# A change to a kernel

A Trainium2 kernel in raw Bass. Each change is traced through the code before it is run; then its result is given, and at the end why.

## The inputs

From the reference program:

~~~python
kernel_name = 'mk_adaln_attn_ffn_d1_seqx_r8_6bf23b'
~~~

The reference program's inputs, by name, type and shape:

~~~text
x: float32 [2, 512, 128]
cond_8: float32 [2, 8]
L0_cond_W_up: float32 [8, 256, 128]
L0_cond_b_up: float32 [8, 256]
L0_cond_W_gate: float32 [8, 256, 128]
L0_cond_b_gate: float32 [8, 256]
L0_cond_W_down: float32 [8, 128, 256]
L0_cond_b_down: float32 [8, 128]
L0_attn_Wq: float32 [128, 128]
L0_attn_bq: float32 [128]
L0_attn_Wk: float32 [128, 128]
L0_attn_bk: float32 [128]
L0_attn_Wv: float32 [128, 128]
L0_attn_bv: float32 [128]
L0_attn_Wo: float32 [128, 128]
L0_attn_bo: float32 [128]
L0_attn_conv_w: float32 [16, 16, 3]
L0_attn_conv_b: float32 [16]
L0_cond2_W_base: float32 [128, 128]
L0_cond2_b_base: float32 [128]
L0_cond2_As: float32 [8, 16, 128]
L0_cond2_Bs: float32 [8, 128, 16]
L0_ffn_wg: float32 [128, 8]
L0_ffn_w1: float32 [8, 128, 512]
L0_ffn_b1: float32 [8, 512]
L0_ffn_w2: float32 [8, 512, 128]
L0_ffn_b2: float32 [8, 128]
~~~

## The kernel

This version passes the check below. Parts that the changes do not touch are left out, as marked.

~~~python
import numpy as np
import concourse.bass as bass
from concourse import mybir
from contextlib import ExitStack
B, S, C = 2, 512, 128
H, DH, TAPS = 16, 8, 3
E, HE, HID = 8, 256, 512
T = B * S
NT = T // 128
QT = S // 128
G = 4
NG = H // G
U = G * QT
RING = 8
AHEAD = 4
TURN = 6
AT_PE = {(0, 1): 12, (0, 6): 0, (0, 8): 2, (0, 10): 3, (0, 13): 6, (0, 15): 1, (1, 2): 7, (NG - 1, 6): 4,
         (NG - 1, 9): 5}
AT_ACT = {(0, 7): 0, (0, 9): 2, (0, 11): 3, (1, 3): 7, (NG - 1, 7): 4, (NG - 1, 10): 5}
AT_DVE = {(0, 2): 12, (0, 11): 3, (0, 14): 6, (1, 0): 1, (1, 1): 7, (1, 5): 8, (NG - 1, 6): 9, (NG - 1, 8): 10,
          (NG - 1, 10): 5}
CAP = T // E
VW = 32
NJ = HID // 128
BQ, BK, BO, BB, CW = 0, 1, 2, 3, 4
CB = CW + H * TAPS
B1 = CB + H
WG = B1 + E * NJ
LW = WG + E
BV = LW + B
NCOLS = BV + C
WU, EB = 0, HE
WGT = EB + 5
WD = WGT + HE
EW = WD + 2 * C
ID, TRI, IO8, IP, IOTA = 0, 128, 256, 264, 272
NCONST = IOTA + E * CAP
def build(nc, cond, wexp, xT, wqkvo, lora, cols, b2row, w1, w2, consts, out):
    f32, f32r = mybir.dt.float32, mybir.dt.float32r
    u32 = mybir.dt.uint32
    ALU, ACT, AX = mybir.AluOpType, mybir.ActivationFunctionType, mybir.AxisListType
    with ExitStack() as ctx:
        def sb(name, shape, dt=f32):
            return ctx.enter_context(nc.sbuf_tensor(name, shape, dt))
        def sem(name):
            return ctx.enter_context(nc.semaphore(name))
        banks = [ctx.enter_context(nc.psum_tensor(n, [128, 512], f32))
                 for n in ("sc0", "sc1", "sc2", "sc3", "tp0", "tp1", "pvbank", "misc")]
        SC, TP, PV, MISC = banks[0:4], banks[4:6], banks[6], banks[7]
        FRONT = [banks[0:4], banks[4:8]]
# ... lines 51 to 63 left out
        b2s = sb("b2s", [128, E * C])
        w1s = sb("w1s", [128, E, HID])
        w2s = sb("w2s", [128, E, NJ, C])
# ... lines 67 to 70 left out
        ident = cst[:, ID:ID + 128]
        RAW = sb("RAW", [128, S])
# ... lines 73 to 76 left out
        V = sb("V", [128, B, QT, H, DH])
        Vst = sb("Vst", [128, QT, G, VW])
# ... lines 79 to 81 left out
        td = sb("td", [128, 2, S])
        kc = sb("kc", [128, S])
        Pb = sb("Pb", [128, RING, S])
        kw, kv = Pb[:, RING - 1, :], Pb[:, RING - 2, :]
        Kh = sb("Kh", [128, 2, S], f32r)
        Kl = sb("Kl", [128, 2, S], f32r)
        spare = sb("spare", [128, 4])
        nbias = sb("nbias", [128, RING])
        PT = sb("PT", [128, G, QT, S])
        rec = sb("rec", [128, QT, 2, G // 2])
        O = sb("O", [128, QT, C])
        OT = sb("OT", [128, S])
        q32 = [RAW, OT]
        x1T, zT = yT[:, 0, :], yT[:, 1, :]
        X1 = sb("X1", [128, NT, C])
        Zh = sb("Zh", [128, NT, C], f32r)
        Zl = sb("Zl", [128, NT, C], f32r)
# ... lines 99 to 103 left out
        slot = sb("slot", [128, NT])
        gval = sb("gval", [128, NT])
        diag = sb("diag", [128, QT, 128], f32r)
        SR = sb("SR", [128, T])
        D = sb("D", [128, NT, T], f32r)
        EOh, EOl = Zh, Zl
        flat = PT[:, :, :, :].rearrange("p g k s -> p (g k s)")
        Ub = [[flat[:, (4 * b + i) * 512:(4 * b + i + 1) * 512] for i in range(2)] for b in range(B)]
        Tb = [[flat[:, (4 * b + 2 + i) * 512:(4 * b + 3 + i) * 512] for i in range(2)] for b in range(B)]
        Sb_ = [[flat[:, 4096 + (4 * b + i) * 512:4096 + (4 * b + i + 1) * 512] for i in range(2)] for b in range(B)]
        Hb = [[flat[:, 4096 + (4 * b + 2 + i) * 512:4096 + (4 * b + 3 + i) * 512] for i in range(2)] for b in range(B)]
        DT = flat[:, 0:1024]
        HT = [flat[:, 1024 + 512 * i:1536 + 512 * i].rearrange("p (j s) -> p j s", j=NJ) for i in range(2)]
        CT = flat[:, 2048:3072]
        OUT = flat[:, 3072:4096].rearrange("p (t m) -> p t m", t=NT)
        COMB = [[t[:, i, :] for t in (Qh, Ql, Kh, Kl) for i in range(2)],
                [D[:, e, 0:S] for e in range(E)]]
        EO = [ta, tc_]
        STAGE_BANK = [[MISC] * 8, [TP[0], SC[2], SC[3], TP[1], MISC, PV, SC[2], TP[0]]]
        names = """spare cond cmax cidx up0 up1 down0 down1 xt0 xt1 wq lora cols b2 w1 w2 cst outd
            hb bsc ones kpad vpad wefmm wefe
            mlp ut sm hm ymm yev qmm kmm vmm qev qhi qlo kev vev
            cw ac d kc hi lo sc mx ex tp evd eva vst pv raw
            otr rcp on o2t ote wo x1 xtr xte zmm zte ztr zhi zlo lgm nl nla nr msk cum rt
            slt gm wzm wze dg srm sre disp0 dsp dtea dted onr k0 kl0 eo hmm heva hevd eom eoh eol dt2
            cmb cte ftr fo""".split()
        s = {n: sem("s_" + n) for n in names}
        block = ctx.enter_context(nc.Block())
        @block.sync
        def _(sp):
            sp.dma_start(condS[:, :], cond).then_inc(s["cond"], 16)
            sp.dma_start(xTs[:, 0:S], xT[:, 0:S]).then_inc(s["xt0"], 16)
            sp.wait_ge(s["cidx"], B)
            for b in range(B):
                e = sp.value_load(cidx[0:1, 8 * b:8 * b + 1], min_val=0, max_val=E - 1)
                for part, at, end in (("up", 0, WGT), ("down", WGT, EW)):
                    sp.dma_start(we[:, b:b + 1, at:end], wexp[bass.ds(e, 1), :, at:end]
                                 .rearrange("e p n -> p e n")).then_inc(s[f"{part}{b}"], 16)
                if b == 0:
                    sp.dma_start(xTs[:, S:T], xT[:, S:T]).then_inc(s["xt1"], 16)
            sp.dma_start(cst[:, :], consts).then_inc(s["cst"], 16)
            sp.dma_start(w1s[:, :, :], w1).then_inc(s["w1"], 16)
            sp.dma_start(w2s[:, :, :, :], w2).then_inc(s["w2"], 16)
            sp.dma_start(b2s[:, :], b2row).then_inc(s["b2"], 16)
            rows = out.rearrange("(t p) c -> p t c", p=128)
            for t, end in ((0, 3), (3, 6), (6, NT)):
                sp.wait_ge(s["fo"], end)
                sp.dma_start(rows[:, t:end, :], OUT[:, t:end, :]).then_inc(s["outd"], 16)
            sp.wait_ge(s["outd"], 16 * 3)
        @block.gpsimd
        def _(pool):
            pool.memset(ones[:, :], 1.0).then_inc(s["ones"], 1)
            for b in range(B):
                pool.memset(Kp[:, b, 0:1], 0.0).then_inc(s["kpad"], 1)
                pool.memset(Kp[:, b, S + 1:S + 2], 0.0).then_inc(s["kpad"], 1)
            pool.memset(Vst[:, :, :, DH:DH + 1], 1.0).then_inc(s["vpad"], 1)
            pool.memset(Vst[:, :, :, DH + 1:VW], 0.0).then_inc(s["vpad"], 1)
            pool.wait_ge(s["cols"], 16)
            def fetch_taps(hd, o, n):
                src = col[:, CW + TAPS * o:CW + TAPS * (o + 1)] if isinstance(o, int) else \
                    col[:, bass.ds(CW + TAPS * o, TAPS)]
                if not isinstance(hd, int) or hd > 1:
                    pool.wait_ge(s["d"], hd - 1)
                pool.tensor_copy(cwS[:, n, :], src).then_inc(s["cw"], 1)
            def low_half(hd, n):
                pool.wait_ge(s["cw"], hd + 2)
                pool.wait_ge(s["hi"], hd + 1)
                pool.tensor_tensor(Kl[:, n, :], kc[:, :], Kh[:, n, :].bitcast(f32), ALU.subtract)\
                    .then_inc(s["lo"], 1)
            def outer_taps(hd, b, n):
                pool.tensor_scalar(ta[:, :], Kp[:, b, 0:S], cwS[:, n, 0:1], 1.0, ALU.mult, ALU.mult)\
                    .then_inc(s["ac"], 1)
                pool.tensor_scalar(tc_[:, :], Kp[:, b, 2:S + 2], cwS[:, n, 2:3], 1.0, ALU.mult, ALU.mult)\
                    .then_inc(s["ac"], 1)
                pool.wait_ge(s["ac"], 2 * hd)
                if not isinstance(hd, int) or hd >= 2:
                    pool.wait_ge(s["kc"], hd - 1)
                pool.tensor_tensor(td[:, n, :], ta[:, :], tc_[:, :], ALU.add).then_inc(s["d"], 1)
            pool.wait_ge(s["kpad"], 2 * B)
            fetch_taps(1, 1, 1)
            pool.wait_ge(s["cw"], 1)
            pool.wait_ge(s["kev"], 1)
            outer_taps(1, 0, 1)
            fetch_taps(2, 2, 0)
            pool.wait_ge(s["cw"], 2)
            outer_taps(2, 0, 0)
            fetch_taps(3, 3, 1)
            low_half(1, 1)
            outer_taps(3, 0, 1)
            pool.wait_ge(s["kev"], 2)
            def group(b, g):
                for j in range(G):
                    hd = H * b + G * g + j
                    o = G * g + j + 4
                    over = isinstance(g, int) and o >= H
                    if isinstance(g, int) and hd + 4 >= B * H:
                        if hd + 2 < B * H:
                            pool.wait_ge(s["hi"], hd + 3)
                            pool.tensor_tensor(Kl[:, j % 2, :], kc[:, :], Kh[:, j % 2, :].bitcast(f32),
                                               ALU.subtract).then_inc(s["lo"], 1)
                        continue
                    fetch_taps(hd + 4, o - H if over else o, j % 2)
                    low_half(hd + 2, j % 2)
                    outer_taps(hd + 4, b + 1 if over else b, j % 2)
            for b in range(B):
                with pool.Fori(0, NG - 1) as g:
                    group(b, g)
                group(b, NG - 1)
        @block.scalar
        def _(act):
# ... lines 214 to 216 left out
            act.wait_ge(s["spare"], 1)
            act.activation(spare[:, 2:3], spare[:, 0:1], ACT.Copy).then_inc(s["ex"], 1)
            act.activation(spare[:, 3:4], spare[:, 1:2], ACT.Copy).then_inc(s["eva"], 1)
            for b in range(B):
                act.wait_ge(s["hb"], b + 1)
# ... lines 222 to 235 left out
            def high_queries(b):
                act.wait_ge(s["qev"], b + 1)
                act.activation(Qh[:, b, :], q32[b][:, :], ACT.Copy).then_inc(s["qhi"], 1)
            def high_first(hd):
                act.wait_ge(s["kc"], hd + 1)
                act.activation(Kh[:, hd, :], kc[:, :], ACT.Copy).then_inc(s["hi"], 1)
            y(0)
            y(1)
# ... lines 244 to 248 left out
            def high_half(hd, n):
                act.wait_ge(s["kc"], hd + 1)
                act.wait_ge(s["sc"], QT * (hd - 1))
                act.activation(Kh[:, n, :], kc[:, :], ACT.Copy).then_inc(s["hi"], 1)
            def exp(n, k):
                act.wait_ge(s["mx"], n + 2)
                act.activation(Pb[:, k, :], Pb[:, k, :], ACT.Exp, bias=nbias[:, k:k + 1], scale=-1.0)\
                    .then_inc(s["ex"], 1)
            def stage_values(b, g):
                act.wait_ge(s["pv"], 2 * (NG * b + g) + 1)
                src = V[:, b, :, bass.ds(G * g, G), :] if not isinstance(g, int) else \
                    V[:, b, :, G * g:G * g + G, :]
                act.activation(Vst[:, :, :, 0:DH], src, ACT.Copy).then_inc(s["vst"], 1)
            def after(b, k):
                tiles = slice(QT * b, QT * (b + 1))
                bank = STAGE_BANK[b][k]
                by_token = bank[:, :].rearrange("p (t m) -> p t m", t=QT)
                if k == 0:
                    act.wait_ge(s["o2t"], b + 1)
                    act.activation(OT[:, :], bank[:, :], ACT.Copy).then_inc(s["ote"], 1)
                elif k == 2:
                    act.wait_ge(s["zmm"], b + 1)
                    act.activation(zT, bank[:, :], ACT.Identity, bias=bz[:, b:b + 1]).then_inc(s["zte"], 1)
                elif k == 3:
                    act.wait_ge(s["nl"], b + 1)
                    act.activation(es[:, :, :], lg[:, :, :], ACT.Exp).then_inc(s["nla"], 1)
                elif k == 4:
                    act.wait_ge(s["xtr"], b + 1)
                    act.activation(X1[:, tiles, :], by_token, ACT.Copy).then_inc(s["xte"], 1)
                elif k == 5:
                    act.wait_ge(s["ztr"], b + 1)
                    act.activation(Zh[:, tiles, :], by_token, ACT.Copy).then_inc(s["zhi"], 1)
                elif k == 7:
                    act.wait_ge(s["srm"], b + 1)
                    act.activation(SR[:, S * b:S * (b + 1)], bank[:, :], ACT.Copy).then_inc(s["sre"], 1)
            def unit(b, g, u):
                n = U * (NG * b + g) + u
                hd = H * b + G * g + u // QT
                if b == 1 and isinstance(g, int) and (g, u) in AT_ACT:
                    after(0, AT_ACT[g, u])
                if u % 2 == 1:
                    act.wait_ge(s["tp"], n + 2)
                    act.activation(PT[:, u // QT % G, :, (u % QT) * 128:(u % QT + 1) * 128],
                                   TP[1][:, :].rearrange("p (k q) -> p k q", k=QT), ACT.Copy)\
                        .then_inc(s["eva"], 1)
                if not isinstance(g, int) or n + AHEAD < U * NG * B:
                    exp(n + AHEAD, (u + AHEAD) % RING)
                if u % QT == 0 and (not isinstance(g, int) or hd + 2 < B * H):
                    high_half(hd + 2, (u // QT) % 2)
                if u == 5:
                    stage_values(b, g)
            for k in range(AHEAD):
                exp(k, k)
            for u in range(TURN):
                if u == 2:
                    high_queries(1)
                elif u == 5:
                    act.wait_ge(s["vev"], B)
                    act.wait_ge(s["vpad"], 2)
                unit(0, 0, u)
            act.wait_ge(s["ones"], 1)
            act.wait_ge(s["cst"], 16)
            act.activation(ones_r[:, :], ones[:, :], ACT.Copy).then_inc(s["onr"], 1)
            act.activation(tri_r[:, :], cst[:, TRI:TRI + 128], ACT.Copy).then_inc(s["onr"], 1)
            with act.Fori(0, NG - 1) as g:
                for u in range(TURN, U + TURN):
                    unit(0, g + u // U, u % U)
            for u in range(TURN, U):
                unit(0, NG - 1, u)
            for u in range(U + TURN):
                unit(1, u // U, u % U)
            with act.Fori(1, NG - 1) as g:
                for u in range(TURN, U + TURN):
                    unit(1, g + u // U, u % U)
            for u in range(TURN, U):
                unit(1, NG - 1, u)
            for k in (0, 2, 3, 4, 5):
                after(1, k)
            act.wait_ge(s["dsp"], 1)
            act.activation(DT[:, 0:512], SC[0][:, :], ACT.Copy).then_inc(s["dtea"], 1)
            def hidden(e):
                act.wait_ge(s["hmm"], e + 1)
# ... lines 331 to 337 left out
            for e in range(E):
                if e % 2 == 1 and e + 1 < E:
                    hidden(e + 1)
                act.wait_ge(s["eo"], e + 1)
                act.activation(EOh[:, e, :], EO[e % 2][:, 0:C], ACT.Copy).then_inc(s["eoh"], 1)
            for i in range(NT // 2):
                act.wait_ge(s["cmb"], 1 + i // 2)
                act.activation(CT[:, i * 256:(i + 1) * 256], (PV, MISC)[i // 2][:, i % 2 * 256:(i % 2 + 1) * 256],
                               ACT.Copy).then_inc(s["cte"], 1)
        @block.vector
        def _(dve):
            dve.memset(nbias[:, 0:1], 0.0).then_inc(s["evd"], 1)
            dve.memset(nbias[:, 1:2], 0.0).then_inc(s["raw"], 1)
            dve.memset(nbias[:, 2:3], 0.0).then_inc(s["mx"], 1)
            dve.memset(nbias[:, 3:4], 0.0).then_inc(s["on"], 1)
            dve.memset(spare[:, 0:2], 0.0).then_inc(s["spare"], 1)
            dve.wait_ge(s["cond"], 16)
            for b in range(B):
# ... lines 356 to 371 left out
            def middle_tap(hd, b, o, n):
                at = CW + TAPS * o + 1
                w = col[:, at:at + 1] if isinstance(o, int) else col[:, bass.ds(at, 1)]
                dve.wait_ge(s["d"], hd)
                if isinstance(hd, int) and hd == 1:
                    dve.wait_ge(s["kl0"], 1)
                else:
                    dve.wait_ge(s["lo"], hd - 1)
                dve.scalar_tensor_tensor(kc[:, :], Kp[:, b, 1:S + 1], w, td[:, n, :], ALU.mult, ALU.add)\
                    .then_inc(s["kc"], 1)
            for b in range(B):
                for i in range(2):
# ... lines 384 to 399 left out
            def values(b):
                dve.wait_ge(s["vmm"], b + 1)
                bv = col[:, BV:BV + C].rearrange("p (a c) -> p a c", a=1).broadcast_to([128, QT, C])
                dve.tensor_tensor(V[:, b, :, :, :].rearrange("p k h d -> p k (h d)"),
                                  FRONT[b][3][:, :].rearrange("p (k c) -> p k c", k=QT), bv, ALU.add)\
                    .then_inc(s["vev"], 1)
            def first_head():
# ... lines 407 to 414 left out
                dve.scalar_tensor_tensor(kc[:, :], Kp[:, 0, 1:S + 1], col[:, CW + 1:CW + 2], kv[:, :],
                                         ALU.mult, ALU.add).then_inc(s["kc"], 1)
            first_head()
            low_queries(0)
            dve.wait_ge(s["hi"], 1)
            dve.tensor_tensor(Kl[:, 0, :], kc[:, :], Kh[:, 0, :].bitcast(f32), ALU.subtract).then_inc(s["kl0"], 1)
            middle_tap(1, 0, 1, 1)
            values(0)
            def maximum(n, k, o):
                cb = col[:, CB + o:CB + o + 1] if isinstance(o, int) else col[:, bass.ds(CB + o, 1)]
                dve.wait_ge(s["sc"], n + 1)
                dve.tensor_scalar(Pb[:, k, :], SC[k % 4][:, :], cb, None, ALU.subtract, ALU.min,
                                  accum_out=nbias[:, k:k + 1]).then_inc(s["mx"], 1)
            def raw_out(b, g):
                dve.wait_ge(s["pv"], 2 * (NG * b + g) + 1)
                dve.wait_ge(s["otr"], NG * b + g)
                dve.tensor_copy(RAW[:, :], PV[:, :]).then_inc(s["raw"], 1)
            def normalise(b, g):
                dve.wait_ge(s["otr"], NG * b + g + 1)
# ... lines 434 to 445 left out
            def over_experts(a):
                return a.rearrange("p (t a) -> p t a", a=1).broadcast_to([128, QT, E])
            io8 = cst[:, IO8:IO8 + E].rearrange("p (a e) -> p a e", a=1).broadcast_to([128, QT, E])
            lmax, ssum, rs, gmax, idx, pos, s1 = (r1[:, i, :] for i in range(7))
            def after(b, k):
                tiles = slice(QT * b, QT * (b + 1))
                bank = MISC if k > 7 else STAGE_BANK[b][k]
                n = [9 * b + (6 if k == 6 else 0)]
                def step(ins):
                    n[0] += 1
                    ins.then_inc(s["nr"], 1)
                    dve.wait_ge(s["nr"], n[0])
                if k == 12:
                    dve.wait_ge(s["wzm"], 1)
                    dve.tensor_copy(wz[:, :, :], bank[:, 0:B * C].rearrange("p (b m) -> p b m", b=B))\
                        .then_inc(s["wze"], 1)
                    dve.tensor_scalar(bz[:, :], bank[:, B * C:B * C + B], col[:, BB:BB + 1], None, ALU.add)\
                        .then_inc(s["wze"], 1)
                elif k == 1:
                    dve.wait_ge(s["wo"], b + 1)
                    dve.scalar_tensor_tensor(x1T, bank[:, :], col[:, BO:BO + 1], xTs[:, S * b:S * (b + 1)],
                                             ALU.add, ALU.add).then_inc(s["x1"], 1)
                elif k == 5:
                    dve.wait_ge(s["zhi"], b + 1)
                    dve.tensor_tensor(Zl[:, tiles, :], bank[:, :].rearrange("p (t m) -> p t m", t=QT),
                                      Zh[:, tiles, :].bitcast(f32), ALU.subtract).then_inc(s["zlo"], 1)
                elif k == 3:
                    L = bank[:, 0:QT * E].rearrange("p (t e) -> p t e", e=E)
                    dve.wait_ge(s["lgm"], b + 1)
                    step(dve.tensor_reduce(lmax, L, AX.X, ALU.max))
                    dve.tensor_tensor(lg[:, :, :], L, over_experts(lmax), ALU.subtract).then_inc(s["nl"], 1)
                    dve.wait_ge(s["nla"], b + 1)
                    dve.tensor_reduce(gmax, es[:, :, :], AX.X, ALU.max).then_inc(s["gm"], 1)
                    step(dve.tensor_reduce(ssum, es[:, :, :], AX.X, ALU.add))
                    step(dve.reciprocal(rs, ssum))
                    dve.tensor_tensor(es[:, :, :], es[:, :, :], over_experts(rs), ALU.mult).then_inc(s["gm"], 1)
                    dve.wait_ge(s["gm"], 3 * b + 1)
                    dve.tensor_tensor(gmax, gmax, rs, ALU.mult).then_inc(s["gm"], 1)
                    dve.wait_ge(s["gm"], 3 * b + 3)
                    step(dve.tensor_tensor(eq[:, :, :], es[:, :, :], over_experts(gmax), ALU.is_equal))
                    step(dve.scalar_tensor_tensor(eq[:, :, :], eq[:, :, :], -float(E), io8, ALU.mult, ALU.add))
                    step(dve.tensor_reduce(idx, eq[:, :, :], AX.X, ALU.min))
                    dve.scalar_tensor_tensor(mask[:, tiles, :], io8, -float(E), over_experts(idx),
                                             ALU.add, ALU.is_equal).then_inc(s["msk"], 1)
                elif k == 6:
                    dve.wait_ge(s["cum"], b + 1)
                    cum = bank[:, 64:64 + QT * E].rearrange("p (t e) -> p t e", e=E)
                    step(dve.tensor_tensor(eq[:, :, :], cum, mask[:, tiles, :].bitcast(f32), ALU.mult))
                    step(dve.tensor_reduce(pos, eq[:, :, :], AX.X, ALU.add))
                    step(dve.scalar_tensor_tensor(s1, idx, float(CAP), pos, ALU.mult, ALU.add))
                    dve.scalar_tensor_tensor(slot[:, tiles], pos, float(CAP), s1, ALU.is_le, ALU.mult)\
                        .then_inc(s["slt"], 1)
                    dve.scalar_tensor_tensor(gval[:, tiles], pos, float(CAP), gmax, ALU.is_le, ALU.mult)\
                        .then_inc(s["rt"], 1)
                elif k == 7:
                    dve.wait_ge(s["slt"], b + 1)
                    per_token = slot[:, tiles].rearrange("p (q a) -> p q a", a=1).broadcast_to([128, QT, 128])
                    dve.tensor_tensor(diag[:, :, :], ident.rearrange("p (a c) -> p a c", a=1)
                                      .broadcast_to([128, QT, 128]), per_token, ALU.mult).then_inc(s["dg"], 1)
                elif k in (8, 9, 10, 11):
                    t = QT * b + k - 8
                    dve.wait_ge(s["slt"], b + 1)
                    dve.tensor_scalar(D[:, t, :], cst[:, IOTA:IOTA + T], slot[:, t:t + 1], None, ALU.is_equal)\
                        .then_inc(s["disp0"], 1)
            def unit(b, g, u):
                n = U * (NG * b + g) + u
                m, j = u + AHEAD, u // QT
                if not (isinstance(g, int) and b + g == 0):
                    if u == 4:
                        raw_out(b, g)
                    elif u == 5:
                        normalise(b, g)
                if b == 1 and isinstance(g, int) and (g, u) in AT_DVE:
                    after(0, AT_DVE[g, u])
                if not isinstance(g, int) or n + AHEAD < U * NG * B:
                    over = isinstance(g, int) and G * g + m // QT >= H
                    maximum(n + AHEAD, m % RING, G * g + m // QT - (H if over else 0))
                if u % 2 == 0:
                    dve.wait_ge(s["tp"], n + 2)
                    dve.tensor_copy(PT[:, j % G, :, (u % QT) * 128:(u % QT + 1) * 128],
                                    TP[0][:, :].rearrange("p (k q) -> p k q", k=QT))\
                        .then_inc(s["evd"], 1)
                if u % QT == 2 and (not isinstance(g, int) or H * b + G * g + j + 3 < B * H):
                    over = isinstance(g, int) and G * g + j + 3 >= H
                    middle_tap(H * b + G * g + j + 3, b + 1 if over else b,
                               G * g + j + 3 - (H if over else 0), (j + 1) % 2)
            for k in range(AHEAD):
                maximum(k, k, 0)
            middle_tap(2, 0, 2, 0)
            for u in range(TURN):
                if u == 1:
                    queries(1)
                elif u == 3:
                    low_queries(1)
                elif u == 5:
                    values(1)
                unit(0, 0, u)
            with dve.Fori(0, NG - 1) as g:
                for u in range(TURN, U + TURN):
                    unit(0, g + u // U, u % U)
            for u in range(TURN, U):
                unit(0, NG - 1, u)
            dve.wait_ge(s["cst"], 16)
            for u in range(U + TURN):
                unit(1, u // U, u % U)
            with dve.Fori(1, NG - 1) as g:
                for u in range(TURN, U + TURN):
                    unit(1, g + u // U, u % U)
            for u in range(TURN, U):
                unit(1, NG - 1, u)
            def spread(e, b):
                dve.tensor_scalar(COMB[b][e], SR[:, S * b:S * (b + 1)], cst[:, IP + e:IP + e + 1],
                                  None, ALU.is_equal).then_inc(s["dt2"], 1)
            dve.wait_ge(s["pv"], 4 * NG + 1)
            dve.wait_ge(s["otr"], B * NG)
            dve.tensor_copy(RAW[:, 0:384], PV[:, 0:384]).then_inc(s["raw"], 1)
            dve.wait_ge(s["pv"], 4 * NG + 2)
            dve.tensor_copy(RAW[:, 384:512], SC[3][:, 0:128]).then_inc(s["raw"], 1)
            dve.wait_ge(s["sre"], 1)
            spread(0, 0)
# ... lines 566 to 575 left out
            dve.tensor_copy(DT[:, 512:1024], SC[1][:, :]).then_inc(s["dted"], 1)
            dve.wait_ge(s["b2"], 16)
            for e in range(E):
                if e % 2 == 0:
# ... lines 580 to 582 left out
                    for j in range(NJ):
                        at = B1 + NJ * (e + 1) + j
                        dve.tensor_scalar(HT[1][:, j, :], SC[3][:, j * 128:(j + 1) * 128],
                                          col[:, at:at + 1], 0.0, ALU.add, ALU.max).then_inc(s["hevd"], 1)
                if e == 0:
                    dve.wait_ge(s["sre"], 2)
# ... lines 589 to 603 left out
        def _(pe):
# ... lines 605 to 646 left out
            def scores(n, hd, b, u):
                k, q = u % 4, u % QT
                qh, ql = Qh[:, b, q * 128:(q + 1) * 128], Ql[:, b, q * 128:(q + 1) * 128]
                h2 = (u // QT) % 2
                if q == 0:
                    pe.wait_ge(s["hi"], hd + 1)
                    pe.wait_ge(s["lo"], hd)
                pe.wait_ge(s["mx"], n - 2)
                pe.matmul(SC[k][:, :], ql, Kh[:, h2, :], start=True, stop=False)
                pe.matmul(SC[k][:, :], qh, Kl[:, h2, :], start=False, stop=False)
                pe.matmul(SC[k][:, :], qh, Kh[:, h2, :], start=False, stop=True).then_inc(s["sc"], 1)
            def outputs(hd, j, gi):
                pe.wait_ge(s["evd"], 2 * hd + 5)
                pe.wait_ge(s["eva"], 2 * hd + 5)
                if j == 0:
                    pe.wait_ge(s["vst"], gi + 1)
                    pe.wait_ge(s["raw"], gi + 1)
                for k in range(QT):
                    for f in range(2):
                        for i in range(2):
                            at = 32 * (2 * f + i)
                            x = PT[:, j + i, k, :].rearrange("p (l f c) -> p l f c", l=2, f=2)[:, :, f, :]
                            mm = pe.matmul(PV[at:at + VW, 128 * j:128 * (j + 2)], Vst[:, k, j + i, :], x,
                                           start=(k == 0), stop=(k == QT - 1))
                mm.then_inc(s["pv"], 1)
            def last_outputs(l):
                bank = (PV[:, 256:384], SC[3][:, 0:128])[l]
                pe.wait_ge(s["evd"], B * H * QT // 2 + l)
                pe.wait_ge(s["eva"], B * H * QT // 2 + l)
                for k in range(QT):
                    for f in range(2):
                        for i in range(2):
                            at, q = 32 * (2 * f + i), 2 * l + f
                            mm = pe.matmul(bank[at:at + VW, :], Vst[:, k, 2 + i, :],
                                           PT[:, 2 + i, k, q * 128:(q + 1) * 128], start=(k == 0), stop=(k == QT - 1))
                mm.then_inc(s["pv"], 1)
            def turn(bank, src, name):
                for q in range(QT):
                    mm = pe.transpose(bank[:, q * 128:(q + 1) * 128], src(q), ident)
                mm.then_inc(s[name], 1)
            def by_token(b, g):
                pe.wait_ge(s["on"], 2 * (NG * b + g) - 1)
                if b and not isinstance(g, int):
                    pe.wait_ge(s["sre"], 1)
                elif b:
                    pe.wait_ge(s["sre" if g else "wze"], 1 if g else 2)
                pe.wait_ge(s["vev"], B)
                pe.wait_ge(s["raw"], NG * b + g + 1)
                turn(MISC, lambda j: RAW[:, j * 128:(j + 1) * 128], "otr")
            def project_x(b):
# ... lines 697 to 699 left out
            def after(b, k):
                bank = MISC if k > 7 else STAGE_BANK[b][k]
                if k == 12:
                    pe.wait_ge(s["on"], 2 * (NG - 1) + 1)
                    for i in range(B):
                        pe.matmul(bank[:, i * C:(i + 1) * C], wq[:, 4, :], weff[:, i, :], start=True, stop=True)
                        mm = pe.matmul(bank[:, B * C + i:B * C + i + 1], weff[:, i, :], col[:, BO:BO + 1],
                                       start=True, stop=True)
                    mm.then_inc(s["wzm"], 1)
                elif k == 0:
                    pe.wait_ge(s["on"], 2 * NG * (b + 1) + 1)
                    turn(bank, lambda q: O[:, q, :], "o2t")
                elif k == 1:
                    if b == 0:
                        pe.wait_ge(s["slt"], 1)
                    pe.wait_ge(s["ote"], b + 1)
                    pe.matmul(bank[:, :], wq[:, 3, :], OT[:, :], start=True, stop=True).then_inc(s["wo"], 1)
                elif k == 2:
                    if b == 0:
                        project_x(b)
                    pe.wait_ge(s["ote"], b + 1)
                    pe.wait_ge(s["wze"], 2)
                    pe.matmul(bank[:, :], wz[:, b, :], OT[:, :], start=False, stop=True).then_inc(s["zmm"], 1)
                elif k == 3:
                    pe.wait_ge(s["zte"], b + 1)
                    for q in range(QT):
                        mm = pe.matmul(bank[:, q * E:(q + 1) * E], zT[:, q * 128:(q + 1) * 128],
                                       col[:, WG:WG + E], start=True, stop=True)
                    mm.then_inc(s["lgm"], 1)
                elif k == 4:
                    pe.wait_ge(s["x1"], b + 1)
                    if b == 0:
                        pe.wait_ge(s["on"], 2 * (2 * NG - 1) + 1)
                    turn(bank, lambda q: x1T[:, q * 128:(q + 1) * 128], "xtr")
                elif k == 5:
                    if b == 0:
                        pe.wait_ge(s["xte"], 1)
                    turn(bank, lambda q: zT[:, q * 128:(q + 1) * 128], "ztr")
                elif k == 6:
                    pe.wait_ge(s["msk"], b + 1)
                    pe.wait_ge(s["onr"], 2)
                    at = bank[:, 64:64 + QT * E].rearrange("p (t e) -> p t e", e=E)
                    mm = pe.matmul(at, tri_r[:, :], mask[:, QT * b:QT * (b + 1), :], start=True, stop=False)
                    for p in range(QT * (b + 1) - 1):
                        first = max(p + 1 - QT * b, 0)
                        mm = pe.matmul(at[:, first:, :], ones_r[:, :],
                                       mask[:, p:p + 1, :].broadcast_to([128, QT - first, E]),
                                       start=False, stop=(p == QT * (b + 1) - 2))
                    mm.then_inc(s["cum"], 1)
                elif k == 7:
                    pe.wait_ge(s["dg"], b + 1)
                    pe.wait_ge(s["x1"], b + 1)
                    pe.matmul(bank[:, :], ones_r[:, :], diag[:, :, :], start=True, stop=True).then_inc(s["srm"], 1)
            def unit(b, g, u):
                gi = NG * b + g
                n, m = U * gi + u, u + AHEAD
                if not isinstance(g, int) or n + AHEAD < U * NG * B:
                    over = isinstance(g, int) and G * g + m // QT >= H
                    scores(n + AHEAD, H * b + G * g + m // QT, b + 1 if over else b, m)
                pe.wait_ge(s["ex"], n + 2)
                pe.wait_ge(s["evd" if u % 2 == 0 else "eva"], (U // 2) * gi + u // 2 + 1)
                for k in range(QT):
                    mm = pe.transpose(TP[u % 2][:, k * 128:(k + 1) * 128],
                                      Pb[:, u % RING, k * 128:(k + 1) * 128], ident)
                mm.then_inc(s["tp"], 1)
                if u % (2 * QT) == 1 and not (isinstance(g, int) and b + g == 0 and u < QT):
                    outputs(H * b + G * g + u // QT - 2, (u // QT - 2) % G, gi - (1 if u < QT else 0))
                if u == 4 and not (isinstance(g, int) and b + g == 0):
                    by_token(b, g)
                if b == 1 and isinstance(g, int) and (g, u) in AT_PE:
                    after(0, AT_PE[g, u])
            pe.wait_ge(s["qhi"], 1)
            pe.wait_ge(s["qlo"], 1)
            pe.wait_ge(s["hi"], 1)
            pe.wait_ge(s["kl0"], 1)
            for k in range(AHEAD):
# ... lines 776 to 779 left out
                pe.matmul(SC[k][:, :], qh, Kl[:, 0, :], start=False, stop=False)
                pe.matmul(SC[k][:, :], qh, Kh[:, 0, :], start=False, stop=True).then_inc(s["sc"], 1)
            pe.wait_ge(s["cst"], 16)
            pe.transpose(TP[0][:, 0:128], ones[:, :], ident).then_inc(s["tp"], 1)
            pe.transpose(TP[0][:, 128:256], ones[:, :], ident).then_inc(s["pv"], 1)
            pe.transpose(TP[0][:, 256:384], ones[:, :], ident).then_inc(s["otr"], 1)
            pe.wait_ge(s["kev"], B)
            for u in range(TURN):
                unit(0, 0, u)
            pe.wait_ge(s["qev"], B)
            with pe.Fori(0, NG - 1) as g:
                for u in range(TURN, U + TURN):
                    unit(0, g + u // U, u % U)
            pe.wait_ge(s["qhi"], B)
            pe.wait_ge(s["qlo"], B)
            for u in range(TURN, U):
                unit(0, NG - 1, u)
            for u in range(U + TURN):
                unit(1, u // U, u % U)
            with pe.Fori(1, NG - 1) as g:
                for u in range(TURN, U + TURN):
                    unit(1, g + u // U, u % U)
            for u in range(TURN, U):
                if u == U - 1:
                    last_outputs(0)
                unit(1, NG - 1, u)
            def dispatch(t, h):
                pe.wait_ge(s["disp0"], t + 1)
                pe.matmul(SC[h][:, :], Zl[:, t, :], D[:, t, 512 * h:512 * (h + 1)], start=(t == 0), stop=False)
                mm = pe.matmul(SC[h][:, :], Zh[:, t, :], D[:, t, 512 * h:512 * (h + 1)],
                               start=False, stop=(t == NT - 1))
                if t == NT - 1:
                    mm.then_inc(s["dsp"], 1)
            pe.wait_ge(s["mx"], U * NG * B + 1)
            dispatch(0, 0)
            dispatch(0, 1)
            last_outputs(1)
            pe.wait_ge(s["on"], 2 * B * NG - 1)
            pe.wait_ge(s["zlo"], 1)
            for i in range(QT):
                pe.wait_ge(s["raw"], B * NG + (1 if i < QT - 1 else 2))
                mm = pe.transpose(MISC[:, i * 128:(i + 1) * 128], RAW[:, i * 128:(i + 1) * 128], ident)
            mm.then_inc(s["otr"], 1)
            dispatch(1, 0)
            dispatch(1, 1)
# ... lines 825 to 839 left out
            def up(e):
                pe.wait_ge(s["dtea" if e < E // 2 else "dted"], 1)
                if e >= 2:
                    pe.wait_ge(s[("heva", "hevd")[e % 2]], NJ * (e // 2))
# ... lines 844 to 881 left out
def kernel(**a):
# ... lines 883 to 922 left out
    args = [nc.dram_tensor(k, v.shape, mybir.dt.from_np(v.dtype), kind="ExternalInput").ap()
            for k, v in arrays.items()]
    out = nc.dram_tensor("out", (T, C), mybir.dt.float32, kind="ExternalOutput").ap()
# ... lines 926 to 929 left out
~~~

## The check

Each version is built for the chip and then run in the instruction-level simulator with its race detector on. The run must end, and the outputs must be finite and agree with the reference within bounds. A version can fail by a data race, a semaphore race, a deadlock, NaN or inf, wrong values, a read of memory that it has not written, or a refusal by the build. The simulator fills memory that was never written with NaN and refuses most reads of bytes that still belong to an earlier tile.

## Change 1, to the kernel above

~~~diff
--- before.py
+++ after.py
@@ -13,12 +13,12 @@
 U = G * QT
 RING = 8
 AHEAD = 4
-TURN = 6
-AT_PE = {(0, 1): 12, (0, 6): 0, (0, 8): 2, (0, 10): 3, (0, 13): 6, (0, 15): 1, (1, 2): 7, (NG - 1, 6): 4,
-         (NG - 1, 9): 5}
-AT_ACT = {(0, 7): 0, (0, 9): 2, (0, 11): 3, (1, 3): 7, (NG - 1, 7): 4, (NG - 1, 10): 5}
-AT_DVE = {(0, 2): 12, (0, 11): 3, (0, 14): 6, (1, 0): 1, (1, 1): 7, (1, 5): 8, (NG - 1, 6): 9, (NG - 1, 8): 10,
-          (NG - 1, 10): 5}
+TURN = 10
+AT_PE = {(0, 5): 12, (0, 10): 0, (0, 12): 2, (0, 14): 3, (1, 1): 6, (1, 3): 1, (1, 6): 7, (NG - 1, 10): 4,
+         (NG - 1, 13): 5}
+AT_ACT = {(0, 11): 0, (0, 13): 2, (0, 15): 3, (1, 7): 7, (NG - 1, 11): 4, (NG - 1, 14): 5}
+AT_DVE = {(0, 6): 12, (0, 15): 3, (1, 2): 6, (1, 4): 1, (1, 5): 7, (1, 9): 8, (NG - 1, 10): 9, (NG - 1, 12): 10,
+          (NG - 1, 14): 5}
 CAP = T // E
 VW = 32
 NJ = HID // 128
@@ -87,7 +87,7 @@
         Kl = sb("Kl", [128, 2, S], f32r)
         spare = sb("spare", [128, 4])
         nbias = sb("nbias", [128, RING])
-        PT = sb("PT", [128, G, QT, S])
+        PT = sb("PT", [128, 16 * S])
         rec = sb("rec", [128, QT, 2, G // 2])
         O = sb("O", [128, QT, C])
         OT = sb("OT", [128, S])
@@ -107,7 +107,12 @@
         SR = sb("SR", [128, T])
         D = sb("D", [128, NT, T], f32r)
         EOh, EOl = Zh, Zl
-        flat = PT[:, :, :, :].rearrange("p g k s -> p (g k s)")
+        flat = PT[:, :]
+        half = 8 * S
+        PTA = flat[:, 0:half].rearrange("p (g k c) -> p g k c", g=G, k=QT)
+        PTB = flat[:, half:2 * half].rearrange("p (w k i c) -> p w k i c", w=2, k=QT, i=4)
+        TB = w2s[:, :, :, :].rearrange("p e j c -> p (e j c)").rearrange("p (w k i c) -> p w k i c", w=2, k=QT, i=4)
+        PTX = TB[:, 1, :, :, :].rearrange("p k i c -> p (k i c)").rearrange("p (h k c) -> p h k c", h=2, k=QT)
         Ub = [[flat[:, (4 * b + i) * 512:(4 * b + i + 1) * 512] for i in range(2)] for b in range(B)]
         Tb = [[flat[:, (4 * b + 2 + i) * 512:(4 * b + 3 + i) * 512] for i in range(2)] for b in range(B)]
         Sb_ = [[flat[:, 4096 + (4 * b + i) * 512:4096 + (4 * b + i + 1) * 512] for i in range(2)] for b in range(B)]
@@ -123,12 +128,14 @@
         names = """spare cond cmax cidx up0 up1 down0 down1 xt0 xt1 wq lora cols b2 w1 w2 cst outd
             hb bsc ones kpad vpad wefmm wefe
             mlp ut sm hm ymm yev qmm kmm vmm qev qhi qlo kev vev
-            cw ac d kc hi lo sc mx ex tp evd eva vst pv raw
+            cw ac d kc hi lo sc mx ex tp tpx eva evx tb tm0 tm1 vst pv raw
             otr rcp on o2t ote wo x1 xtr xte zmm zte ztr zhi zlo lgm nl nla nr msk cum rt
             slt gm wzm wze dg srm sre disp0 dsp dtea dted onr k0 kl0 eo hmm heva hevd eom eoh eol dt2
             cmb cte ftr fo""".split()
         s = {n: sem("s_" + n) for n in names}
         block = ctx.enter_context(nc.Block())
+        def last_pair(b, g, u):
+            return b == B - 1 and isinstance(g, int) and g == NG - 1 and u >= U // 2
         @block.sync
         def _(sp):
             sp.dma_start(condS[:, :], cond).then_inc(s["cond"], 16)
@@ -143,8 +150,20 @@
                     sp.dma_start(xTs[:, S:T], xT[:, S:T]).then_inc(s["xt1"], 16)
             sp.dma_start(cst[:, :], consts).then_inc(s["cst"], 16)
             sp.dma_start(w1s[:, :, :], w1).then_inc(s["w1"], 16)
+            sp.dma_start(b2s[:, :], b2row).then_inc(s["b2"], 16)
+            def cross(pair, w):
+                sp.wait_ge(s["tb"], 4 * pair + 4)
+                sp.wait_ge(s["pv"], pair)
+                for i in range(4):
+                    for i2 in range(4):
+                        sp.dma_start(PTB[32 * i2:32 * i2 + 32, w, :, i, :], TB[32 * i:32 * i + 32, w, :, i2, :])\
+                            .then_inc(s[f"tm{w}"], 16)
+            with sp.Fori(0, B * NG - 1) as g:
+                for w in range(2):
+                    cross(2 * g + w, w)
+            cross(2 * (B * NG - 1), 0)
+            sp.wait_ge(s["pv"], 4 * NG + 2)
             sp.dma_start(w2s[:, :, :, :], w2).then_inc(s["w2"], 16)
-            sp.dma_start(b2s[:, :], b2row).then_inc(s["b2"], 16)
             rows = out.rearrange("(t p) c -> p t c", p=128)
             for t, end in ((0, 3), (3, 6), (6, NT)):
                 sp.wait_ge(s["fo"], end)
@@ -287,22 +306,24 @@
                 if b == 1 and isinstance(g, int) and (g, u) in AT_ACT:
                     after(0, AT_ACT[g, u])
                 if u % 2 == 1:
-                    act.wait_ge(s["tp"], n + 2)
-                    act.activation(PT[:, u // QT % G, :, (u % QT) * 128:(u % QT + 1) * 128],
-                                   TP[1][:, :].rearrange("p (k q) -> p k q", k=QT), ACT.Copy)\
+                    half_tile = u % QT // 2
+                    bank = TP[1 if last_pair(b, g, u) else u // 2 % 2]
+                    act.wait_ge(s["tp"], U // 2 * (NG * b + g) + u // 2 + 2)
+                    act.activation(PTA[:, u // QT % G, :, half_tile * 128:(half_tile + 1) * 128],
+                                   bank[:, :].rearrange("p (k q) -> p k q", k=QT), ACT.Copy)\
                         .then_inc(s["eva"], 1)
                 if not isinstance(g, int) or n + AHEAD < U * NG * B:
                     exp(n + AHEAD, (u + AHEAD) % RING)
                 if u % QT == 0 and (not isinstance(g, int) or hd + 2 < B * H):
                     high_half(hd + 2, (u // QT) % 2)
-                if u == 5:
+                if u == 9:
                     stage_values(b, g)
             for k in range(AHEAD):
                 exp(k, k)
             for u in range(TURN):
                 if u == 2:
                     high_queries(1)
-                elif u == 5:
+                elif u == 9:
                     act.wait_ge(s["vev"], B)
                     act.wait_ge(s["vpad"], 2)
                 unit(0, 0, u)
@@ -315,13 +336,8 @@
                     unit(0, g + u // U, u % U)
             for u in range(TURN, U):
                 unit(0, NG - 1, u)
-            for u in range(U + TURN):
+            for u in range(NG * U):
                 unit(1, u // U, u % U)
-            with act.Fori(1, NG - 1) as g:
-                for u in range(TURN, U + TURN):
-                    unit(1, g + u // U, u % U)
-            for u in range(TURN, U):
-                unit(1, NG - 1, u)
             for k in (0, 2, 3, 4, 5):
                 after(1, k)
             act.wait_ge(s["dsp"], 1)
@@ -346,7 +362,7 @@
                                ACT.Copy).then_inc(s["cte"], 1)
         @block.vector
         def _(dve):
-            dve.memset(nbias[:, 0:1], 0.0).then_inc(s["evd"], 1)
+            dve.memset(nbias[:, 0:1], 0.0)
             dve.memset(nbias[:, 1:2], 0.0).then_inc(s["raw"], 1)
             dve.memset(nbias[:, 2:3], 0.0).then_inc(s["mx"], 1)
             dve.memset(nbias[:, 3:4], 0.0).then_inc(s["on"], 1)
@@ -511,20 +527,34 @@
                 n = U * (NG * b + g) + u
                 m, j = u + AHEAD, u // QT
                 if not (isinstance(g, int) and b + g == 0):
-                    if u == 4:
+                    if u == 8:
                         raw_out(b, g)
-                    elif u == 5:
+                    elif u == 9:
                         normalise(b, g)
                 if b == 1 and isinstance(g, int) and (g, u) in AT_DVE:
                     after(0, AT_DVE[g, u])
                 if not isinstance(g, int) or n + AHEAD < U * NG * B:
                     over = isinstance(g, int) and G * g + m // QT >= H
+                    if u % 2 == 1 and (not isinstance(g, int) or n >= 5):
+                        dve.wait_ge(s["tp"], U // 2 * (NG * b + g) + u // 2)
+                    elif u % 2 == 0 and (not isinstance(g, int) or n >= 4):
+                        dve.wait_ge(s["tb"], U // 2 * (NG * b + g) + u // 2 - 1)
                     maximum(n + AHEAD, m % RING, G * g + m // QT - (H if over else 0))
-                if u % 2 == 0:
-                    dve.wait_ge(s["tp"], n + 2)
-                    dve.tensor_copy(PT[:, j % G, :, (u % QT) * 128:(u % QT + 1) * 128],
+                half_tile, w = u % QT // 2, u // (2 * QT)
+                if last_pair(b, g, u) and u % 2 == 0:
+                    dve.wait_ge(s["tpx"], (u - U // 2) // 2 + 1)
+                    if u == U // 2:
+                        dve.wait_ge(s["tm1"], 256 * (B * NG - 1))
+                    dve.tensor_copy(PTX[:, j % 2, :, half_tile * 128:(half_tile + 1) * 128],
                                     TP[0][:, :].rearrange("p (k q) -> p k q", k=QT))\
-                        .then_inc(s["evd"], 1)
+                        .then_inc(s["evx"], 1)
+                elif u % 2 == 0:
+                    if u % (2 * QT) == 0 and (not isinstance(g, int) or b + g > 0):
+                        dve.wait_ge(s[f"tm{w}"], 256 * (NG * b + g))
+                    dve.wait_ge(s["ex"], n + 2)
+                    at = 64 * (j % 2) + 32 * half_tile
+                    dve.transpose(TB[:, w, :, :, at:at + 32].rearrange("p k i c -> p (k i) c"),
+                                  Pb[:, u % RING, :].rearrange("p (k c) -> p k c", c=32)).then_inc(s["tb"], 1)
                 if u % QT == 2 and (not isinstance(g, int) or H * b + G * g + j + 3 < B * H):
                     over = isinstance(g, int) and G * g + j + 3 >= H
                     middle_tap(H * b + G * g + j + 3, b + 1 if over else b,
@@ -540,19 +570,14 @@
                 elif u == 5:
                     values(1)
                 unit(0, 0, u)
-            with dve.Fori(0, NG - 1) as g:
+            with dve.Fori(0, NG - 2) as g:
                 for u in range(TURN, U + TURN):
                     unit(0, g + u // U, u % U)
-            for u in range(TURN, U):
-                unit(0, NG - 1, u)
+            for u in range(TURN, 2 * U):
+                unit(0, NG - 2 + u // U, u % U)
             dve.wait_ge(s["cst"], 16)
-            for u in range(U + TURN):
+            for u in range(NG * U):
                 unit(1, u // U, u % U)
-            with dve.Fori(1, NG - 1) as g:
-                for u in range(TURN, U + TURN):
-                    unit(1, g + u // U, u % U)
-            for u in range(TURN, U):
-                unit(1, NG - 1, u)
             def spread(e, b):
                 dve.tensor_scalar(COMB[b][e], SR[:, S * b:S * (b + 1)], cst[:, IP + e:IP + e + 1],
                                   None, ALU.is_equal).then_inc(s["dt2"], 1)
@@ -655,30 +680,32 @@
                 pe.matmul(SC[k][:, :], ql, Kh[:, h2, :], start=True, stop=False)
                 pe.matmul(SC[k][:, :], qh, Kl[:, h2, :], start=False, stop=False)
                 pe.matmul(SC[k][:, :], qh, Kh[:, h2, :], start=False, stop=True).then_inc(s["sc"], 1)
-            def outputs(hd, j, gi):
-                pe.wait_ge(s["evd"], 2 * hd + 5)
-                pe.wait_ge(s["eva"], 2 * hd + 5)
-                if j == 0:
+            def outputs(pair, w, gi):
+                pe.wait_ge(s["eva"], 4 * pair + 5)
+                pe.wait_ge(s[f"tm{w}"], 256 * gi + 256)
+                if w == 0:
                     pe.wait_ge(s["vst"], gi + 1)
                     pe.wait_ge(s["raw"], gi + 1)
                 for k in range(QT):
                     for f in range(2):
                         for i in range(2):
                             at = 32 * (2 * f + i)
-                            x = PT[:, j + i, k, :].rearrange("p (l f c) -> p l f c", l=2, f=2)[:, :, f, :]
-                            mm = pe.matmul(PV[at:at + VW, 128 * j:128 * (j + 2)], Vst[:, k, j + i, :], x,
+                            x = PTA[:, 2 * w + i, k, :] if f else \
+                                PTB[:, w, k, :, 64 * i:64 * i + 64].rearrange("p i (t c) -> p t i c", t=2)
+                            mm = pe.matmul(PV[at:at + VW, 256 * w:256 * w + 256], Vst[:, k, 2 * w + i, :], x,
                                            start=(k == 0), stop=(k == QT - 1))
                 mm.then_inc(s["pv"], 1)
             def last_outputs(l):
                 bank = (PV[:, 256:384], SC[3][:, 0:128])[l]
-                pe.wait_ge(s["evd"], B * H * QT // 2 + l)
+                pe.wait_ge(s["evx"], 3 + l)
                 pe.wait_ge(s["eva"], B * H * QT // 2 + l)
                 for k in range(QT):
                     for f in range(2):
                         for i in range(2):
-                            at, q = 32 * (2 * f + i), 2 * l + f
-                            mm = pe.matmul(bank[at:at + VW, :], Vst[:, k, 2 + i, :],
-                                           PT[:, 2 + i, k, q * 128:(q + 1) * 128], start=(k == 0), stop=(k == QT - 1))
+                            at = 32 * (2 * f + i)
+                            x = (PTX[:, i, k], PTA[:, 2 + i, k])[f][:, 128 * l:128 * l + 128]
+                            mm = pe.matmul(bank[at:at + VW, :], Vst[:, k, 2 + i, :], x,
+                                           start=(k == 0), stop=(k == QT - 1))
                 mm.then_inc(s["pv"], 1)
             def turn(bank, src, name):
                 for q in range(QT):
@@ -756,15 +783,28 @@
                 if not isinstance(g, int) or n + AHEAD < U * NG * B:
                     over = isinstance(g, int) and G * g + m // QT >= H
                     scores(n + AHEAD, H * b + G * g + m // QT, b + 1 if over else b, m)
-                pe.wait_ge(s["ex"], n + 2)
-                pe.wait_ge(s["evd" if u % 2 == 0 else "eva"], (U // 2) * gi + u // 2 + 1)
-                for k in range(QT):
-                    mm = pe.transpose(TP[u % 2][:, k * 128:(k + 1) * 128],
-                                      Pb[:, u % RING, k * 128:(k + 1) * 128], ident)
-                mm.then_inc(s["tp"], 1)
-                if u % (2 * QT) == 1 and not (isinstance(g, int) and b + g == 0 and u < QT):
-                    outputs(H * b + G * g + u // QT - 2, (u // QT - 2) % G, gi - (1 if u < QT else 0))
-                if u == 4 and not (isinstance(g, int) and b + g == 0):
+                odd = U // 2 * gi + u // 2
+                if u % 2 or last_pair(b, g, u):
+                    pe.wait_ge(s["ex"], n + 2)
+                    if last_pair(b, g, u):
+                        bank = TP[u % 2]
+                        if u % 2 == 0 and u > U // 2:
+                            pe.wait_ge(s["evx"], (u - U // 2) // 2)
+                        else:
+                            pe.wait_ge(s["eva"], odd + u % 2)
+                    else:
+                        bank = TP[u // 2 % 2]
+                        if not isinstance(g, int) or odd > 0:
+                            pe.wait_ge(s["eva"], odd)
+                    for k in range(QT):
+                        mm = pe.transpose(bank[:, k * 128:(k + 1) * 128],
+                                          Pb[:, u % RING, k * 128:(k + 1) * 128], ident)
+                    mm.then_inc(s["tp" if u % 2 else "tpx"], 1)
+                if u == U // 2 - 1 and not (isinstance(g, int) and b + g == 0):
+                    outputs(2 * gi - 1, 1, gi - 1)
+                elif u == U - 1:
+                    outputs(2 * gi, 0, gi)
+                if u == 8 and not (isinstance(g, int) and b + g == 0):
                     by_token(b, g)
                 if b == 1 and isinstance(g, int) and (g, u) in AT_PE:
                     after(0, AT_PE[g, u])
@@ -794,15 +834,9 @@
             pe.wait_ge(s["qlo"], B)
             for u in range(TURN, U):
                 unit(0, NG - 1, u)
-            for u in range(U + TURN):
+            for u in range(NG * U):
                 unit(1, u // U, u % U)
-            with pe.Fori(1, NG - 1) as g:
-                for u in range(TURN, U + TURN):
-                    unit(1, g + u // U, u % U)
-            for u in range(TURN, U):
-                if u == U - 1:
-                    last_outputs(0)
-                unit(1, NG - 1, u)
+            last_outputs(0)
             def dispatch(t, h):
                 pe.wait_ge(s["disp0"], t + 1)
                 pe.matmul(SC[h][:, :], Zl[:, t, :], D[:, t, 512 * h:512 * (h + 1)], start=(t == 0), stop=False)
~~~

### Trace

1. Hunks in order.
 - TURN goes from 6 to 10, and the AT_* tables move (MISC stages).
 - PT becomes flat [128, 8192]. PTA is the lower 4096 (odd query tiles) and PTB the upper 4096 (even tiles). TB is a view of w2s, and PTX is TB's w=1 half.
 - evd is removed; tpx, evx, tb, tm0 and tm1 are added, with `last_pair`.
 - SP: b2 goes earlier, 16 `cross` DMAs per pair are added, and w2 goes last.
 - ACT: odd tiles alternate TP banks, `stage_values` moves to u=9, and b=1 is unrolled.
 - DVE: the evd increment is dropped, raw_out/normalise move to 8/9, new waits precede `maximum`, `dve.transpose` goes into TB, TP[0] is evacuated into PTX for the last pair, and the Fori is shortened.
 - PE: `outputs`, `last_outputs` and `unit` are rewritten, and b=1 is unrolled.

2. Layout of the block transpose. w2s has 8·4·128 = 4096 floats per partition, so TB is w2, k4, i4, c128. `dve.transpose` works in 32×32 blocks: TB[32a+r, w, k, i2, at+c] = P[query 32a+c, key 128k+32·i2+r]. The DMA `PTB[32*i2.., w, :, i, :] <- TB[32*i.., w, :, i2, :]` puts this at partition 32·i2+r, block i=a. Both sides are [32,4,128], and partitions are stepped only in dim 0. So PTB's partition is the key within tile k. Reading `64*i:64*i+64` as `p t i c` gives columns (t, 32a+c), which are query tiles 0 and 2 in order. `at = 64*(j%2)+32*half_tile` matches.

3. Output columns. Before, f=q%2 chose the quadrant and l=q//2 the 128 columns. Now f=1 reads PTA[:, head, k, 0:256] (tiles 1, 3) and f=0 reads PTB (tiles 0, 2), into PV 256w..256w+256. The result is the same. Each (f,i) is its own quadrant, so start at k=0 clears bits only in its own quadrant.

4. Can `maximum` overwrite a ring slot still being read? At unit n it writes tile n+4 over tile n-4. For n even, tb after tile n-4 is n/2-1, and the wait is U/2·gi+u//2-1, which is the same. For n=5, tile 1 gives tp=2 (one initial increment), and the wait is 5//2=2. For n=121 the wait is 60, and tile 117 (odd index 58) gives 1+59=60. The nbias slot is covered too, since each reader first waited on `ex`.

5. TP banks. Odd index o uses TP[o%2] and waits eva>=o. Tile o-2's evacuation brings eva to o. ACT waits tp>=o+2, which is 1+(o+1). On entering the last pair, u=8 uses TP[0] and waits eva>=60, meaning index 58 is evacuated. u=9 uses TP[1] and waits 61, meaning index 59 is evacuated. u=10 waits evx>=1, u=12 waits 2, u=14 waits 3. DVE waits tpx 1..4. All agree.

6. Is PTA overwritten before `outputs` reads it? Pair 2gi is read after PE u=15, and its slots are next written at ACT u=1 behind a later transpose's tp. Pair 2gi-1 is read at u=7, and slot 2 is rewritten at u=9 behind its tp. The Trainium skill (TensorE page) states that MATMULs start and complete in program order, so tp covers the earlier reads. `eva >= 4*pair+5` is one initial increment plus 4(pair+1).

7. Cross-DMA counts. There are 16 DMAs of 16, so 256 per pair.
 - Pair 0: tb>=4, tiles 0,2,4,6.
 - Pair 2: pv>=2, i.e. outputs(0) is done with PTB w=0.
 - Pair 13: tb>=56, pv>=13; outputs(11) gives 13.
 - Pair 14, after the loop: tb>=60, pv>=14.
 DVE reuses TB[w] after tm{w}>=256·gi. PE waits 256·gi+256.

8. Could increments of the next pair on the same tm satisfy a wait early? Cross(2gi+2) needs pv>=2gi+2, reached only after outputs(2gi), which already waited for the full 256(gi+1). DVE also waits the full value before producing the tb that starts it. Every wait is for the full sum of one batch, as the DMA page of the Trainium skill requires, so the partial counts do no harm.

9. Aliases. PTB, the upper half of PT, held Sb_/Hb in the front. The first cross waits tb>=4, so tile 6 is scored after `pe.wait_ge(s["kev"], B)`, after the front matmuls; ACT's part is ordered through ex. w2s is loaded after pv>=18: 1 + 15 outputs + 2 last_outputs = 18. By then all TB and PTX readers have finished. PTX is first written after tm1>=1792 = 7·256 (pairs 1..13). The hidden/down consumers of w2 are left out; the printed lines only show that the semaphore keeps its meaning.

10. Deadlock through the new ring? PE u=7 waits tm1>=256gi, which needs tile 14 of the previous group and pv>=2gi-1; both are earlier. DVE u=8 raw_out waits pv>=2gi+1, given by PE u=7. ACT u=9 stage_values waits on the same. PE u=8 by_token waits raw gi+1, from DVE u=8, and DVE u=9 normalise waits otr from there. PE u=15 waits tm0 (tile 6), vst (ACT u=9) and raw (DVE u=8). SP's waits follow the order PE produces pv. No cycle is found.

11. Loop limits. At u=6 of g=3, `middle_tap` reaches head index 12+1+3=16, which would wrap. DVE's Fori stops at trips 0,1 and the rest is unrolled, so `over` is evaluated. PE's Fori reaches u=9 of g=3, where m=13 is head 15, so b+1 is not needed yet; qhi/qlo waits precede u=10. ACT needs no per-head column there.

12. MISC stages.
 - k12 at PE (0,5), DVE (0,6), before by_token at 8 (wze>=2).
 - k0 at (0,10) waits on>=9, after normalise at 9. ACT 11, PE 12, ACT 13, PE 14, then DVE/ACT 15.
 - k6: PE (1,1), DVE (1,2). k1: PE (1,3) after slt, DVE (1,4). k7: DVE (1,5), PE (1,6), ACT (1,7), before by_token at 8 (sre).
 - Last group: PE 10 waits on>=15 (normalise at 9), ACT 11, PE 13 after xte, ACT/DVE 14.
 Each write has a wait on the previous reader.

13. last_outputs. l=0: evx>=3 is tiles 120, 122, 124; eva>=64 is up to tile 125. l=1: 4 and 65. `PTX[:, i, k][:, 128*l:...]` is tile 2l and PTA is tile 2l+1, as before. TP[0] and TP[1] are thus free before the b=1 tail stages. DVE reads PV only after pv>=17, while PE then writes SC[3], a different bank.

14. Legality. The DVE page of the Trainium skill gives 32×32 block transposes SBUF to SBUF. The fp32 3-D form is not spelled out there. The moving operand has three free dims and 256 columns. SBUF does not grow. The dropped evd increment on nbias[:, 0:1] is no longer needed, since evd and its waits are gone; DVE waits for its own later `cmax` before `maximum` rewrites it, and readers wait on mx.

15. Weighing: no fault was found. The riskiest access is the DMA write into PTB beside PE's reads, closed by `sp.wait_ge(s["pv"], pair)` and PE's `tm{w}` wait. What remains is the form of the fp32 `dve.transpose` and the unseen users of w2s. The forecast is a pass.

Verdict before the run: it passes the check (chance of passing: 77 in 100).

### Result

The version failed with a data race.

~~~text
RaceCondition: Single-core race (core 0)
READ(Zl) without proper synchronization with prior op WRITE(Zl) which is DVE instruction #307, but this READ is only synchronized with DVE instructions through #306.
Prior Instruction I-1914 : DVE TensorTensor wait:S[s_zhi]>=1 out=[dt.float32r@Zl_set:[[1024, 128], [1, 512]]] in=[dt.float32@misc_set:[[512, 128], [1, 512]], dt.float32@Zh_set:[[1024, 128], [1, 512]]] op=AluOpType.subtract  update:S[s_zlo]++1
Current Instruction I-3296 :  PE Matmult wait:S[s_disp0]>=1 out=[dt.float32@sc0_set:[[512, 128], [1, 512]]] in=[dt.float32r@D_set:[[8192, 128], [1, 512]], dt.float32r@Zl_set:[[1024, 128], [1, 128]]] start_tensor_calc=True stop_tensor_calc=False tile_size=(128, 128) tile_position=(0, 0) 
~~~

## Trying a fix

The message pairs DVE #307, the `Zl` subtract that increments `zlo`, with PE's first `dispatch(0, 0)` matmul, whose DVE ordering reaches only #306. Formerly stage 5 ran at `(NG - 1, 10)` on DVE, before the last `maximum` at u=11, which writes tile 127. So `mx >= U * NG * B + 1 = 129` covered it. The new `(NG - 1, 14): 5` entry puts the subtract behind that maximum, and behind the u=12 copy that gives `evx >= 3` in `last_outputs(0)`. `disp0 >= 1` comes from group 1. PE's `zlo` wait stands only after `dispatch(0, 0)`, `dispatch(0, 1)` and `last_outputs(1)`. The repair must order all batch-0 `Zl` reads after stage 5. Moving that wait ahead of both dispatches does so and keeps the new schedule. It also covers the `Zh` reads, since DVE waited for `zhi`.

~~~diff
--- before.py
+++ after.py
@@ -846,9 +846,9 @@
                     mm.then_inc(s["dsp"], 1)
             pe.wait_ge(s["mx"], U * NG * B + 1)
+            pe.wait_ge(s["zlo"], 1)
             dispatch(0, 0)
             dispatch(0, 1)
             last_outputs(1)
             pe.wait_ge(s["on"], 2 * B * NG - 1)
-            pe.wait_ge(s["zlo"], 1)
             for i in range(QT):
                 pe.wait_ge(s["raw"], B * NG + (1 if i < QT - 1 else 2))
~~~

`zlo >= 1` directly names DVE's subtract, so every later PE read of batch-0 `Zl` is ordered. No deadlock follows: the subtract needs `zhi` from ACT at u=14, which needs `ztr` from PE at u=13, already issued. DVE needs nothing from the dispatches to reach it. The later MISC transposes stay behind the moved wait in program order. The remaining risk is a second fault in the left-out tail or the `w2s` users, hidden until now. Chance of passing: 80 in 100.

The patched version passed the check.

The run confirms that `zlo` before `dispatch(0, 0)` removes the reported race, and no second fault showed; the patched version was not run on a chip. It cures the fault and adds no excess order: both dispatches read `Zl`, and `last_outputs(1)` already waits for `evx` 4, the u=14 copy issued after the subtract. The schedule of change 1 stays whole. No other printed place needs mending.

## Why change 1 failed

`disp0` says that D is ready, not `Zl`. In the passing kernel the guard was implicit: counts of other DVE work, `evd` and `mx`, which happened to end after stage 5 in the same engine's order. Nothing in `dispatch` named `Zl`.

The rule is in the Trainium skill's architecture page: engines run in parallel and are ordered only by semaphores. A chip could therefore read old Zl bytes and give wrong values, depending on timing (not run).

The trace in hindsight. Step 12 went wrong. It walked stage 5 as "PE 13 after xte, ACT/DVE 14" and closed with "Each write has a wait on the previous reader". That tests reuse of the MISC bank, not who reads the stage's products, Zh and Zl.

Step 13 looked at the tail, but only at `last_outputs` and the PSUM banks around it. No step visited `dispatch(0, 0)`, printed just below as unchanged code. Step 15 drew the false conclusion: it forecast a pass and named only the form of `dve.transpose` and the unseen users of `w2s` as what remained, while the unguarded reads of Zl and Zh stood in printed code.

Counting would have shown it: `maximum(n + AHEAD, ...)` stops at n=123, which is u=11, so `mx` is complete before the new u=14.

Zh had the same gap. `zhi` now comes at ACT u=14, while PE waits `eva` only to 64, the copy of u=13. The patched version closes both gaps with one wait. The other recounted figures hold: 18 for `pv`, 256 per pair, and the `tb` and `tp` waits before `maximum`.

To carry over. When a schedule table moves a producer later on its engine, find every consumer of its output and recount whether a semaphore it waits on, directly or through a chain of waits on other engines, such as a last-iteration count of other work, still reaches the awaited count only after the producer.
